# A change to a kernel

A Trainium2 kernel in raw Bass. Each change is traced through the code before it is run; then its result is given, and at the end why.

## The inputs

From the reference program:

~~~python
kernel_name = 'mk_seq_postln_d1_jaxref_r4_b9ac87'
~~~

The reference program's inputs, by name, type and shape:

~~~text
L0_attn_x: float32 [4, 1024, 256]
L0_attn_Wq: float32 [256, 256]
L0_attn_Wk: float32 [256, 256]
L0_attn_Wv: float32 [256, 512]
L0_attn_Wg: float32 [256, 512]
L0_attn_gk_w1: float32 [256, 16]
L0_attn_gk_w2: float32 [16, 256]
L0_attn_gk_b: float32 [256]
L0_attn_Wo: float32 [512, 256]
L0_attn_rms_w: float32 [128]
L0_ffn_w1_w: float32 [1024, 256]
L0_ffn_w1_s: float32 [1024]
L0_ffn_w2_w: float32 [1024, 256]
L0_ffn_w2_s: float32 [1024]
L0_ffn_h1_w: float32 [1024, 1024]
L0_ffn_h1_s: float32 [1024]
L0_ffn_h2_w: float32 [1024, 1024]
L0_ffn_h2_s: float32 [1024]
L0_ffn_w3_w: float32 [256, 1024]
L0_ffn_w3_s: float32 [256]
~~~

## The kernel

This version passes the check below. Parts that the changes do not touch are left out, as marked.

~~~python
import numpy as np
import concourse.bass as bass
from concourse import mybir
from contextlib import ExitStack
F32 = mybir.dt.float32
F32R = mybir.dt.float32r
I32 = mybir.dt.int32
ALU = mybir.AluOpType
ACT = mybir.ActivationFunctionType
AX = mybir.AxisListType.X
P = 128
B, T, D = 4, 1024, 256
H, HK, HV = 4, 64, 128
LR = 16
DV = H * HV
C = 128
NT = T // C
TOK = B * C
KC = D // P
HP = H // 2
G = HP * B
LEVELS = 7
HID = 1024
MC = HID // P
EPS = 1e-5
GATE_NORM = 16.0
NQ = HP * 8
NL = HP * 7
NG = 15
N123 = 2 * KC * HID + MC * D
NH = MC * HID
LOOKS = 4
NCHECK = NT * LOOKS
CW = (N123 + 2 * NH) // NCHECK
def level_masks():
    m = np.zeros((P, LEVELS, 64), np.float32)
    for l in range(LEVELS):
        s = 1 << l
        for col in range(64):
            block = col // s
            m[2 * s * block:2 * s * block + s, l, col] = 1.0
    return m
def build(nc, x, xT, w_attn, w_o, gk1, gk2, gk_b, rms_w, w123, wh1, wh2, s_in, w3_s, consts, level_mask, out):
    ctx = ExitStack()
    with ctx:
        def sem(name):
            return ctx.enter_context(nc.semaphore(name))
        def sb_in(scope):
            return lambda name, shape, dt=F32: scope.enter_context(nc.sbuf_tensor(name, shape, dt))
        sb = sb_in(ctx)
        ps = ctx.enter_context(nc.psum_tensor("ps", [P, 8, 512], F32))
# ... lines 52 to 57 left out
        def x1_tile(t):
            return x1[:, bass.ds(t * (B * D), B * D)]
        def x1_row(t, b):
            return x1[:, bass.ds(t * (B * D) + b * D, D)]
# ... lines 62 to 85 left out
        xs = a_("xs", [P, KC, TOK])
# ... lines 87 to 95 left out
        q2 = a_("q2", [P, G, 2, C])
# ... lines 97 to 123 left out
        tot_at = {l: sum(G * (C >> m) for m in range(1, l)) for l in range(1, LEVELS + 1)}
        def total(l):
            n = C >> l
            if l == 0:
                return decay[:, :, :]
            flat = tot[:, :, :].rearrange("p g c -> p (g c)")
            return flat[:, tot_at[l]:tot_at[l] + G * n].rearrange("p (g n) -> p g n", g=G)
# ... lines 131 to 147 left out
        dw = nc.dram_tensor("dw", [P, N123 + 2 * NH], F32, kind="Internal").ap()
# ... lines 149 to 160 left out
        flag_done = sem("flag_done")
        zeroed = sem("zeroed")
        gk1_split = sem("gk1_split")
        w_split = sem("w_split")
        x_in = sem("x_in")
        xtok_in = sem("xtok_in")
        x_split = sem("x_split")
        g_done = sem("g_done")
        g_out = sem("g_out")
        ln_g = sem("ln_g")
        neg_g = sem("neg_g")
        act_chain = sem("act_chain")
        w_hi = sem("w_hi")
        decay_ready = sem("decay_ready")
        q_ready = sem("q_ready")
        k_ready = sem("k_ready")
        tot_ready = sem("tot_ready")
        qk_ready = sem("qk_ready")
        lev_done = sem("lev_done")
        lev_out = sem("lev_out")
        diag_done = sem("diag_done")
        diag_out = sem("diag_out")
        kt_done = sem("kt_done")
        kt_out = sem("kt_out")
# ... lines 185 to 227 left out
        block = ctx.enter_context(nc.Block())
        passed = {nc.vector.engine: sem("passed_dve"), nc.gpsimd.engine: sem("passed_pool")}
        def wait_alone(eng, semaphore, value):
            eng.wait_ge(semaphore, value)
            eng.sem_inc(passed[eng.engine], 1)
        def g_vg(t, j):
            return t * NG + (7 + j)
        def g_next(t, j):
            return t * NG + (15 + j)
        @block.sync
        def _(sp):
            sp.dma_start(xs[:], xT[0]).then_inc(x_in, 16)
            sp.dma_start(raw_gk1, gk1).then_inc(gates_in, 16)
            sp.dma_start(gk2_sb[:], gk2).then_inc(gates_in, 16)
            sp.dma_start(gkb_sb[:], gk_b).then_inc(gates_in, 16)
            sp.dma_start(raw_attn[:, :, 0:2 * D], w_attn[:, :, 0:2 * D]).then_inc(wqk_in, 16)
            sp.dma_start(raw_attn[:, :, 2 * D:], w_attn[:, :, 2 * D:]).then_inc(wrest_in, 16)
            sp.dma_start(raw_o, w_o).then_inc(wrest_in, 16)
            sp.dma_start(cst[:], consts).then_inc(consts_in, 16)
            sp.dma_start(masks[:], level_mask).then_inc(consts_in, 16)
            sp.dma_start(rms[:], rms_w.partition_broadcast(P)).then_inc(consts_in, 16)
            sp.dma_start(w3s[:], w3_s.partition_broadcast(P)).then_inc(consts_in, 16)
            sp.dma_start(scales[:], s_in).then_inc(consts_in, 16)
            sp.dma_start(dw[:, 0:N123], w123).then_inc(w123_copied, 16)
            sp.wait_ge(w123_copied, 16)
            def stage_piece(t, i, free=True):
                if free:
                    sp.wait_ge(checked, t * LOOKS + i - 1)
                sp.dma_start(stage[:, i % 2, :], dw[:, bass.ds(t * LOOKS * CW + i * CW, CW)]).then_inc(stage_in[i % 2], 16)
            def tile_loads(t, more_x=True, first=False):
                stage_piece(t, 0, free=not first)
                stage_piece(t, 1, free=not first)
                if more_x:
                    sp.wait_ge(x_split, t + 1)
                    sp.dma_start(xs[:], xT[bass.ds(t + 1, 1)].rearrange("o p c n -> (o p) c n")).then_inc(x_in, 16)
                else:
                    stage_piece(t, 2)
                    stage_piece(t, 3)
                if not first:
                    sp.wait_ge(y_out, t * B)
                sp.dma_start(xtok[:], x[:, bass.ds(t * C, C), :].rearrange("b p d -> p b d")).then_inc(xtok_in, 16)
                if more_x:
                    stage_piece(t, 2)
                    stage_piece(t, 3)
            tile_loads(0, first=True)
            sp.dma_start(w123r[:].bitcast(F32), dw[:, 0:N123]).then_inc(w123_in, 16)
            sp.dma_start(dw[:, N123:N123 + NH], wh1).then_inc(wh_copied, 16)
            sp.dma_start(dw[:, N123 + NH:], wh2).then_inc(wh_copied, 16)
            tile_loads(1)
            sp.wait_ge(wh_copied, 32)
            with sp.Fori(2, NT - 1) as t:
                tile_loads(t)
            tile_loads(NT - 1, more_x=False)
            sp.wait_ge(g_done, g_vg(NT - 1, 8))
            sp.wait_ge(lev_out, NT * NL)
            sp.dma_start(wh1r[:].bitcast(F32), dw[:, N123:N123 + NH].rearrange("p (c n) -> p c n", c=MC)).then_inc(wh1_in, 16)
            sp.wait_ge(o_done, NT * B)
            sp.dma_start(wh2r[:].bitcast(F32), dw[:, N123 + NH:].rearrange("p (c n) -> p c n", c=MC)).then_inc(wh2_in, 16)
            with sp.Fori(0, NT) as t:
                sp.wait_ge(y2_ready, t + 1)
                sp.dma_start(out[:, bass.ds(t * C, C), :].rearrange("b p d -> p b d"),
                             x1_tile(t).rearrange("p (b d) -> p b d", b=B)).then_inc(stored, 16)
            sp.wait_ge(stored, 16 * NT)
        @block.tensor
        def _(pe):
            def split_product(dst, pairs):
                n = 3 * len(pairs)
                i = 0
                for w_hi, w_lo, x_h, x_l in pairs:
                    for a, b in ((w_hi, x_h), (w_hi, x_l), (w_lo, x_h)):
                        last = nc.tensor.matmul(dst, a, b, start=i == 0, stop=i == n - 1)
                        i += 1
                return last
            def feature_group(n, j, t_is_first=False):
                if not (t_is_first and j < 3):
                    pe.wait_ge(g_out, n - 2)
                bank = bank_g[j % 3]
# ... lines 305 to 307 left out
                elif j < 3:
                    pe.wait_ge(g_out, n - j + 1)
                    m = j - 1
                    last = nc.tensor.matmul(ps[:, bank, :], gk2_sb[:, m * P:(m + 1) * P], r_sb,
                                            start=True, stop=True)
                else:
                    off = (j - 3) * P
                    last = split_product(ps[:, bank, :], [
# ... lines 316 to 318 left out
            def token_group(t, j):
                pe.wait_ge(g_out, g_vg(t, j) - 2)
                b = j % B
                off = 2 * D if j < B else 4 * D
                last = split_product(ps[:, bank_g[(7 + j) % 3], :], [
                    (x_hi[:, c, b * C:(b + 1) * C], x_lo[:, c, b * C:(b + 1) * C],
                     wa_hi[:, c, off:off + DV], wa_lo[:, c, off:off + DV]) for c in range(KC)])
                last.then_inc(g_done, 1)
            def level(t, l, first=False):
                s = 1 << l
                for hp in range(HP):
                    pe.wait_ge(q_ready, t * NQ + HP * l + hp + 1)
                    if l == 0:
                        pe.wait_ge(g_out, t * NG + 7)
                        if not first:
                            pe.wait_ge(st_out, t * B - 1 + hp)
                    else:
                        pe.wait_ge(k_ready, t * NL + HP * (l - 1) + hp + 1)
                        pe.wait_ge(lev_out, t * NL + HP * (l - 1) + hp + 1)
                    for b in range(B):
                        g = hp * B + b
                        right = q2[:, g, :, :].rearrange("p h (n s) -> p h n s", s=2 * s)[:, :, :, s:2 * s]
                        last = nc.tensor.matmul(ps[:, bank_s[hp], b * C:(b + 1) * C], k[:, g, :], right,
                                                start=True, stop=True)
                    last.then_inc(lev_done, 1)
            def diag(t):
                pe.wait_ge(qk_ready, t + 1)
                for g in range(G):
                    last = nc.tensor.matmul(ps[:, bank_x, 2 * g:2 * g + 2], qk[:, g, :], select,
                                            start=True, stop=True)
                last.then_inc(diag_done, 1)
            def transpose_o(t, b):
                if b == 0:
                    pe.wait_ge(diag_out, t + 2)
                else:
                    pe.wait_ge(ogt_lo_out, t * B + b)
                pe.wait_ge(og_ready, t * B + b + 1)
                for h in range(H):
                    last = nc.tensor.transpose(ps[:, bank_x, h * P:(h + 1) * P],
                                               og[:, b, h * P:(h + 1) * P], ident)
                last.then_inc(ogt_done, 1)
            def project_o(t, b):
                pe.wait_ge(ogt_lo_out, t * B + b + 1)
                if b >= 2:
                    pe.wait_ge(y_out, t * B + b - 1)
                split_product(ps[:, bank_o[b % 2], 0:D], [
                    (ogt_hi[:, h, :], ogt_lo[:, h, :], wo_hi[:, h, :], wo_lo[:, h, :])
                    for h in range(H)]).then_inc(wo_done, 1)
            def transpose_k(t):
                for hp in range(HP):
                    pe.wait_ge(lev_out, t * NL + NL - HP + hp + 1)
                    pe.wait_ge(k_ready, t * NL + NL - HP + hp + 1)
                    for b in range(B):
                        g = hp * B + b
                        last = nc.tensor.transpose(ps[:, bank_s[hp], b * P:(b + 1) * P], k[:, g, :], ident)
                    last.then_inc(kt_done, 1)
            def attend(t, b, first):
                if b == 0:
                    pe.wait_ge(q_ready, t * NQ + NQ)
                    pe.wait_ge(g_out, g_vg(t, 3) + 1)
                    pe.wait_ge(diag_out, t + 1)
                    if first:
                        pe.wait_ge(zeroed, 4)
                    else:
                        pe.wait_ge(y_out, t * B)
                        pe.wait_ge(st_out, t * B)
                if b >= 2:
                    pe.wait_ge(o_out, t * B + b - 1)
                for hp in range(HP):
                    g = hp * B + b
                    for par in range(2):
                        h = 2 * hp + par
                        dst = ps[:, bank_o[b % 2], h * HV:(h + 1) * HV]
                        nc.tensor.matmul(dst, q2[:, g, par, :], state[:, g, par, :], start=True, stop=False)
                        last = nc.tensor.matmul(dst, att[:, g, par, :], v[:, b, h * HV:(h + 1) * HV],
                                                start=False, stop=True)
                last.then_inc(o_done, 1)
            def new_state(t, b):
                pe.wait_ge(kt_out, t * HP + HP)
                if b >= 2:
                    pe.wait_ge(st_out, t * B + b - 1)
                for hp in range(HP):
                    g = hp * B + b
                    last = nc.tensor.matmul(ps[:, bank_s[b % 2], hp * 2 * HV:(hp + 1) * 2 * HV], kt[:, g, :],
                                            v[:, b, hp * 2 * HV:(hp + 1) * 2 * HV], start=True, stop=True)
                last.then_inc(st_done, 1)
            def transpose_x1(src):
                for c in range(KC):
                    for b in range(B):
                        last = nc.tensor.transpose(ps[:, 6 + c, b * C:(b + 1) * C], src(b, c), ident)
                    last.then_inc(tp_done, 1)
            def tile(t, first=False, last=False):
                if first:
                    pe.wait_ge(w_split, 2)
                    pe.wait_ge(consts_in, 5 * 16)
                token_group(t, 0)
                level(t, 0, first)
                diag(t)
                token_group(t, 1)
                level(t, 1)
                token_group(t, 2)
                if not first:
                    transpose_o(t - 1, 0)
                for b in range(3):
                    level(t, 2 + b)
                    if not first:
                        project_o(t - 1, b)
                        transpose_o(t - 1, b + 1)
                    if b < 2:
                        token_group(t, 3 + b)
                level(t, 5)
                if not first:
                    project_o(t - 1, 3)
                token_group(t, 5)
                level(t, 6)
                token_group(t, 6)
                token_group(t, 7)
                if last:
                    pe.wait_ge(lev_out, NT * NL)
                    transpose_x1(lambda b, c: x1[:, b * D + c * P:b * D + (c + 1) * P])
                    for b in range(B):
                        attend(t, b, first)
                    return
                transpose_k(t)
                nxt = lambda j: feature_group(g_next(t, j), j)
                attend(t, 0, first)
                pe.wait_ge(x_split, t + 2)
                nxt(0)
                new_state(t, 0)
                attend(t, 1, first)
                nxt(1)
                nxt(2)
                new_state(t, 1)
                attend(t, 2, first)
                nxt(3)
                new_state(t, 2)
                attend(t, 3, first)
                nxt(4)
                new_state(t, 3)
                nxt(5)
                nxt(6)
# ... lines 460 to 472 left out
            def ffn(exact):
                as_is = (lambda a: a) if exact else (lambda a: a.bitcast(F32))
                def product(dst, w, h_hi, h_lo, m, ready):
                    n = w.shape[1]
                    for c in range(n):
                        ready(c)
                        for half in (h_hi, h_lo):
                            last = nc.tensor.matmul(
                                dst, as_is(w[:, c, m * P:(m + 1) * P]), as_is(half[:, c, :]),
                                start=c == 0 and half is h_hi, stop=c == n - 1 and half is h_lo)
                    return last
                def last_heads(b):
                    pe.wait_ge(og_ready, (NT - 1) * B + b + 1)
                    if b == 0:
                        pe.wait_ge(o_out, NT * B)
                    else:
                        pe.wait_ge(ogt_lo_out, (NT - 1) * B + b)
                    for h in range(H):
                        last = nc.tensor.transpose(ps[:, bank_o[0], h * P:(h + 1) * P],
                                                   og[:, b, h * P:(h + 1) * P], ident)
                    last.then_inc(ogt_done, 1)
                def last_project(b):
                    pe.wait_ge(ogt_lo_out, (NT - 1) * B + b + 1)
                    if b:
                        pe.wait_ge(y_out, (NT - 1) * B + b)
                    split_product(ps[:, bank_o[1], 0:D], [
                        (ogt_hi[:, h, :], ogt_lo[:, h, :], wo_hi[:, h, :], wo_lo[:, h, :])
                        for h in range(H)]).then_inc(wo_done, 1)
                def ffn_tile(t, first=False, last=False):
                    for m in range(MC):
# ... lines 503 to 510 left out
                        def ready(c):
                            if m == 0:
                                pe.wait_ge(tp_lo, t * KC + c + 1)
                        bank = pair_1[m % 3]
                        product(ps[:, bank, :], w1r, x1t_hi, x1t_lo, m, ready)
                        product(ps[:, bank + 1, :], w2r, x1t_hi, x1t_lo, m,
                                lambda c: None).then_inc(f1_done, 1)
                        if first and 3 <= m < 7:
                            last_project(m - 3)
# ... lines 520 to 528 left out
                        def ready(c):
                            if m == 0:
                                pe.wait_ge(lo_ready, t * 3 * MC + c + 1)
# ... lines 532 to 536 left out
                        def ready(c):
                            if m == 0:
                                pe.wait_ge(lo_ready, t * 3 * MC + MC + c + 1)
# ... lines 540 to 570 left out
        def _(act):
            chain = [0]
            def evacuate(n, j, dst, func, **kw):
                act.wait_ge(g_done, n + 1)
                nc.scalar.activation(dst, ps[0:dst.shape[0], bank_g[j % 3], :], func, **kw).then_inc(g_out, 1)
            def half(hp):
                return slice(hp * B, (hp + 1) * B)
            def feature_out(n, j, t=None):
                if j == 0:
                    if t is not None:
                        act.wait_ge(x1_done, t)
                    evacuate(n, j, r_sb, ACT.Copy)
                elif j < 3:
                    evacuate(n, j, gl[:, half(j - 1), :].rearrange("p b c -> p (b c)"), ACT.Identity,
                             bias=gkb_sb[:, j - 1:j])
                elif j < 5:
                    evacuate(n, j, q[:, half(j - 3), :].rearrange("p b c -> p (b c)"), ACT.Copy,
                             scale=HK ** -0.5)
                else:
                    evacuate(n, j, k[:, half(j - 5), :].rearrange("p b c -> p (b c)"), ACT.Copy)
            def softplus(t, n, first=False):
                act.preload_act_table_set("natural_log_exp_and_others")
                act.wait_ge(g_out, n)
                if not first:
                    act.wait_ge(diag_done, t)
                nc.scalar.activation(ex[:], gl[:], ACT.Abs).then_inc(act_chain, 1)
                act.wait_ge(act_chain, t * 2 + 1)
                nc.scalar.activation(ex[:], ex[:], ACT.Exp, scale=-1.0).then_inc(act_chain, 1)
                act.wait_ge(act_chain, t * 2 + 2)
                nc.scalar.activation(ex[:], ex[:], ACT.Ln, bias=1.0).then_inc(ln_g, 1)
            def decays(t):
                act.wait_ge(neg_g, t + 1)
                nc.scalar.activation(decay[:], ex[:], ACT.Exp, scale=1.0 / GATE_NORM).then_inc(decay_ready, 1)
            def hi_o(t, b):
                act.wait_ge(ogt_done, t * B + b + 1)
                nc.scalar.activation(ogt_hi[:].rearrange("p h c -> p (h c)"), ps[:, bank_x, :],
                                     ACT.Copy).then_inc(ogt_hi_out, 1)
            def v_out(t, b):
                evacuate(g_vg(t, b), 7 + b, v[:, b, :], ACT.Copy)
            def gate_out(t, b):
                evacuate(g_vg(t, 4 + b), 11 + b, gate[:, b, :], ACT.Silu)
            def square(t, b):
                act.wait_ge(o_done, t * B + b + 1)
                if b:
                    act.wait_ge(o_out, t * B + b)
                nc.scalar.activation(sq[:], ps[:, bank_o[b % 2], :], ACT.Square).then_inc(sq_done, 1)
            def x1_hi(t):
                for c in range(KC):
                    act.wait_ge(tp_done, t * KC + c + 1)
                    nc.scalar.activation(x1t_hi[:, c, :], ps[:, 6 + c, :], ACT.Copy).then_inc(tp_hi, 1)
            def root_heads(t):
                act.wait_ge(rms_in, t + 1)
                nc.scalar.activation(sroot, smean, ACT.Sqrt).then_inc(rms_root, 1)
            def normed_heads(t):
                act.wait_ge(rrms_done, t + 1)
                for b in range(B):
                    for h in range(H):
                        o_h = og[:, b, h * HV:(h + 1) * HV]
                        op = nc.scalar.activation(o_h, o_h, ACT.Copy, scale=rrms[:, b * H + h:b * H + h + 1])
                    op.then_inc(og_ready, 1)
            def round_piece(t, i, first=False):
                act.wait_ge(stage_in[i % 2], t * (LOOKS // 2 * 16) + (i // 2 + 1) * 16)
                if not first:
                    act.wait_ge(checked, t * LOOKS + i)
                nc.scalar.activation(rounded[:], stage[:, i % 2, :], ACT.Copy).then_inc(rounded_done, 1)
            def tile(t, first=False, last=False):
                v_out(t, 0)
                if not first:
                    root_heads(t - 1)
                    normed_heads(t - 1)
                v_out(t, 1)
                if last:
                    round_piece(t, 0)
                v_out(t, 2)
                if not first:
                    hi_o(t - 1, 0)
                for b in range(1, 4):
                    if not first:
                        hi_o(t - 1, b)
                    if b < 3:
                        (v_out if b == 1 else gate_out)(t, 3 if b == 1 else 0)
                    if last:
                        round_piece(t, b)
                if not last:
                    round_piece(t, 0, first)
                for b in range(1, 4):
                    gate_out(t, b)
                if not first:
                    act.wait_ge(ln_in, t)
                    nc.scalar.activation(sdev, vare, ACT.Sqrt).then_inc(ln_root, 1)
                if last:
                    x1_hi(0)
                    for b in range(B):
                        square(t, b)
                    return
                for hp in range(HP):
                    act.wait_ge(kt_done, t * HP + hp + 1)
                    nc.scalar.activation(kt[:, half(hp), :].rearrange("p b c -> p (b c)"),
                                         ps[:, bank_s[hp], :], ACT.Copy).then_inc(kt_out, 1)
                nxt = lambda j: feature_out(g_next(t, j), j, None if first else t)
                square(t, 0)
                nxt(0)
                round_piece(t, 1)
                square(t, 1)
                round_piece(t, 2)
                nxt(1)
                nxt(2)
                softplus(t + 1, g_next(t, 3))
                round_piece(t, 3)
                square(t, 2)
                nxt(3)
                decays(t + 1)
                square(t, 3)
                nxt(4)
                nxt(5)
                nxt(6)
            act.wait_ge(gates_in, 3 * 16)
            for j in range(3):
                feature_out(j, j)
            softplus(0, 3, first=True)
            for j in range(3, 7):
                feature_out(j, j)
            decays(0)
            tile(0, first=True)
            with act.Fori(1, NT - 1) as t:
                tile(t)
            tile(NT - 1, last=True)
            def hi_part(t, m):
                act.wait_ge(ha_ready, t * MC + m + 1)
                nc.scalar.activation(ha_hi[:, m, :], hf[:, m % 2, :], ACT.Copy).then_inc(hi1_ready, 1)
            def gelu(t, layer, m):
                j = layer * MC + m
                act.wait_ge(f23_done, t * 2 * MC + (j - MC) + 1)
                act.wait_ge(lo_ready, t * 3 * MC + j - 1)
                nc.scalar.activation(hf[:, m % 2, :], ps[:, m % 4, :], ACT.Gelu,
                                     scale=scales[:, layer + 1, m:m + 1]).then_inc(gelu_done, 1)
            def last_heads_hi(b):
                act.wait_ge(ogt_done, (NT - 1) * B + b + 1)
                nc.scalar.activation(ogt_hi[:].rearrange("p h c -> p (h c)"), ps[:, bank_o[0], :],
                                     ACT.Copy).then_inc(ogt_hi_out, 1)
            def root_y2(n):
                act.wait_ge(ln2_in, n)
                nc.scalar.activation(sdev, vare, ACT.Sqrt).then_inc(ln2_root, 1)
            def ffn_tile(t, first=False, last=False):
                for m in range(MC):
                    if first and 3 <= m < 7:
                        last_heads_hi(m - 3)
                    act.wait_ge(f1_done, t * MC + m + 1)
                    if not (first and m < 2):
                        act.wait_ge(ha_ready, t * MC + m - 1)
                    nc.scalar.activation(sil[:, m % 2, :], ps[:, pair_1[m % 3], :], ACT.Silu,
# ... lines 722 to 725 left out
                if first:
                    act.wait_ge(ln_in, NT)
                    nc.scalar.activation(sdev, vare, ACT.Sqrt).then_inc(ln_root, 1)
                else:
                    root_y2(t)
                for m in range(MC):
# ... lines 732 to 743 left out
        def _(dve):
            def split_x(t):
                dve.wait_ge(x_in, t * 16 + 16)
                nc.vector.tensor_copy(x_hi[:], xs[:]).then_inc(xh_done, 1)
                dve.wait_ge(xh_done, t + 1)
                nc.vector.tensor_tensor(x_lo[:], xs[:], x_hi[:].bitcast(F32), ALU.subtract).then_inc(x_split, 1)
            def start_q(t, hp, n_q):
                dve.wait_ge(g_out, n_q)
                dve.wait_ge(decay_ready, t + 1)
                for par in range(2):
                    rows, gs = slice(par * HK, (par + 1) * HK), slice(hp * B, (hp + 1) * B)
                    op = nc.vector.tensor_tensor(q2[rows, gs, par, :], q[rows, gs, :], decay[rows, gs, :],
                                                 ALU.mult)
                op.then_inc(q_ready, 1)
            def level(t, l, first=False):
                s = 1 << l
                n = C // (2 * s)
                for hp in range(HP):
                    gs = slice(hp * B, (hp + 1) * B)
                    dve.wait_ge(lev_done, t * NL + HP * l + hp + 1)
                    dve.wait_ge(q_ready, t * NQ + HP * l + hp + 1)
                    if l or hp or not first:
                        dve.wait_ge(lev_out, t * NL + HP * l + hp)
                    if l == 1:
                        dve.wait_ge(diag_out, t + 1)
                    if l:
                        dve.wait_ge(tot_ready, t * LEVELS + l)
                    for par in range(2):
                        rows = slice(par * HK, (par + 1) * HK)
                        left = total(l)[rows, gs].rearrange("p g (n two) -> p g n two", two=2)[:, :, :, 0:1]
                        right = q2[rows, gs, par, :].rearrange("p g (n s) -> p g n s", s=2 * s)[:, :, :, s:2 * s]
                        op = nc.vector.tensor_tensor(right, right, left.to_broadcast([HK, B, n, s]), ALU.mult)
                    op.then_inc(q_ready, 1)
                    dst = att[:, gs, :, :].rearrange("p g h (n s) -> p (g h) n s", s=2 * s)[:, :, :, s:2 * s]
                    src = ps[:, bank_s[hp], :].rearrange("p (g n s) -> p g n s", n=n, s=s)
                    msk = masks[:, l, :].bitcast(I32).rearrange("p (o n s) -> p o n s", o=1, s=s)
                    nc.vector.copy_predicated(dst, msk.to_broadcast([P, 2 * B, n, s]), src).then_inc(lev_out, 1)
            def diagonal(t):
                dve.wait_ge(lev_out, t * NL + HP)
                wait_alone(dve, diag_done, t + 1)
                src = ps[:, bank_x, 0:2 * G].rearrange("p (g o) -> p g o", o=1)
                msk = ident.bitcast(I32).rearrange("p (o c) -> p o c", o=1)
                nc.vector.copy_predicated(att[:].rearrange("p g h c -> p (g h) c"),
                                          msk.to_broadcast([P, 2 * G, C]),
                                          src.to_broadcast([P, 2 * G, C])).then_inc(diag_out, 1)
            def inverse_roots(t):
                dve.wait_ge(rms_root, t + 1)
                nc.vector.reciprocal(rrms, sroot).then_inc(rrms_done, 1)
            def normed_heads(t):
                dve.wait_ge(rrms_done, t + 1)
                for b in range(B):
                    o_h = og[:, b, :].rearrange("p (h n) -> p h n", h=H)
                    sc = rrms[:, b * H:(b + 1) * H].rearrange("p (h o) -> p h o", o=1)
                    nc.vector.tensor_tensor(o_h, o_h, sc.to_broadcast([P, H, HV]), ALU.mult).then_inc(og_ready, 1)
            def lo_o(t, b):
                dve.wait_ge(ogt_hi_out, t * B + b + 1)
                nc.vector.tensor_tensor(ogt_lo[:].rearrange("p h c -> p (h c)"), ps[:, bank_x, :],
                                        ogt_hi[:].bitcast(F32).rearrange("p h c -> p (h c)"),
                                        ALU.subtract).then_inc(ogt_lo_out, 1)
            def residual(t, b, bank=None):
                if b == 0:
                    dve.wait_ge(xtok_in, t * 16 + 16)
                dve.wait_ge(wo_done, t * B + b + 1)
                bank = bank_o[b % 2] if bank is None else bank
                nc.vector.tensor_tensor(y[:, b, :], ps[:, bank, 0:D], xtok[:, b, :],
                                        ALU.add).then_inc(y_out, 1)
                dve.wait_ge(y_out, t * B + b + 1)
                nc.vector.bn_stats(stats[:, b, :], y[:, b, :]).then_inc(st_stats, 1)
                wait_alone(dve, st_stats, t * B + b + 1)
                nc.vector.bn_aggr(mv[:, b, :], stats[:, b, :]).then_inc(st_aggr, 1)
            def var_eps(n_aggr, done):
                dve.wait_ge(st_aggr, n_aggr)
                nc.vector.tensor_scalar(vare, mv[:, :, 1:2].rearrange("p b o -> p (b o)"), EPS, None,
                                        ALU.add).then_inc(done, 1)
            def norm_rows(src, dst, n_root, root, last_sem, n_rstd):
                dve.wait_ge(root, n_root)
                nc.vector.reciprocal(rstd, sdev).then_inc(rstd_done, 1)
                dve.wait_ge(rstd_done, n_rstd)
                for b in range(B):
                    op = nc.vector.tensor_scalar(dst(b), src(b), mv[:, b, 0:1], rstd[:, b:b + 1],
                                                 ALU.subtract, ALU.mult)
                op.then_inc(last_sem, 1)
            def finish_x1(t):
                norm_rows(lambda b: y[:, b, :], lambda b: x1_row(t, b), t + 1, ln_root, x1_done, t + 1)
            def neg_gate(t):
                dve.wait_ge(ln_g, t + 1)
                nc.vector.scalar_tensor_tensor(ex[:], gl[:], 0.0, ex[:], ALU.min, ALU.subtract).then_inc(neg_g, 1)
            def heads_out(t, b):
                dve.wait_ge(gw_ready, t * B + b + 1)
                dve.wait_ge(sq_done, t * B + b + 1)
                nc.vector.tensor_tensor(og[:, b, :], ps[:, bank_o[b % 2], :], gate[:, b, :], ALU.mult)
                nc.vector.tensor_reduce(ssum[:, b * H:(b + 1) * H], sq[:].rearrange("p (h n) -> p h n", h=H),
                                        AX, ALU.add).then_inc(o_out, 1)
            def state_out(t, b):
                dve.wait_ge(st_done, t * B + b + 1)
                if b == 0:
                    dve.wait_ge(tot_ready, t * LEVELS + LEVELS)
                for hp in range(HP):
                    g = hp * B + b
# ... lines 843 to 849 left out
            def head_means(t):
                dve.wait_ge(o_out, t * B + B)
                nc.vector.tensor_scalar(smean, ssum, 1.0 / HV, EPS, ALU.mult, ALU.add).then_inc(rms_in, 1)
            def x1_lo(t):
                for c in range(KC):
                    dve.wait_ge(tp_hi, t * KC + c + 1)
                    nc.vector.tensor_tensor(x1t_lo[:, c, :], ps[:, 6 + c, :], x1t_hi[:, c, :].bitcast(F32),
                                            ALU.subtract).then_inc(tp_lo, 1)
            def flag():
                dve.wait_ge(checked, NCHECK)
                nc.vector.tensor_reduce(flag_p, unequal, AX, ALU.max).then_inc(flag_local, 1)
                dve.wait_ge(flag_all, 1)
                nc.vector.tensor_scalar(flag_i[:], flag_f, 0.0, None, ALU.is_gt).then_inc(flag_done, 1)
            def look(t, i):
                dve.wait_ge(rounded_done, t * LOOKS + i + 1)
                nc.vector.scalar_tensor_tensor(rounded[:].bitcast(F32), stage[:, i % 2, :], 1.0,
                                               rounded[:].bitcast(F32), ALU.mult, ALU.not_equal,
                                               accum_out=unequal[:, bass.ds(t * LOOKS + i, 1)]).then_inc(checked, 1)
            def tile(t, first=False, last=False):
                if not first:
                    inverse_roots(t - 1)
                level(t, 0, first)
                diagonal(t)
                level(t, 1)
                if last:
                    look(t, 0)
                if not first:
                    lo_o(t - 1, 0)
                for b in range(3):
                    level(t, 2 + b)
                    if not first:
                        residual(t - 1, b)
                        lo_o(t - 1, b + 1)
                    if last:
                        look(t, b + 1)
                level(t, 5)
                if not last:
                    look(t, 0)
                if not first:
                    residual(t - 1, 3)
                    var_eps(t * B, ln_in)
                level(t, 6)
                if last:
                    flag()
                else:
                    dve.wait_ge(g_done, g_vg(t, 8))
                    split_x(t + 1)
                if not first:
                    finish_x1(t - 1)
                if last:
                    x1_lo(0)
                    for b in range(B):
                        heads_out(t, b)
                    head_means(t)
                    return
                heads_out(t, 0)
                state_out(t, 0)
                look(t, 1)
                heads_out(t, 1)
                state_out(t, 1)
                look(t, 2)
                neg_gate(t + 1)
                look(t, 3)
                heads_out(t, 2)
                state_out(t, 2)
                dve.wait_ge(o_done, t * B + B)
                start_q(t + 1, 0, g_next(t, 4))
                state_out(t, 3)
                start_q(t + 1, 1, g_next(t, 5))
                heads_out(t, 3)
                head_means(t)
            split_x(0)
            dve.wait_ge(gates_in, 3 * 16)
            dve.wait_ge(zeroed, 4)
            nc.vector.tensor_copy(gk1_hi[:, :, 0:LR], raw_gk1).then_inc(gk1_split, 1)
            dve.wait_ge(gk1_split, 1)
            nc.vector.tensor_tensor(gk1_lo[:, :, 0:LR], raw_gk1, gk1_hi[:, :, 0:LR].bitcast(F32),
                                    ALU.subtract).then_inc(gk1_split, 1)
            dve.wait_ge(wqk_in, 16)
            nc.vector.tensor_copy(wa_hi[:, :, 0:2 * D], raw_attn[:, :, 0:2 * D]).then_inc(w_hi, 1)
            dve.wait_ge(w_hi, 1)
            nc.vector.tensor_tensor(wa_lo[:, :, 0:2 * D], raw_attn[:, :, 0:2 * D],
                                    wa_hi[:, :, 0:2 * D].bitcast(F32), ALU.subtract).then_inc(w_split, 1)
            dve.wait_ge(wrest_in, 32)
            nc.vector.tensor_copy(wa_hi[:, :, 2 * D:], raw_attn[:, :, 2 * D:]).then_inc(w_hi, 1)
            nc.vector.tensor_copy(wo_hi[:], raw_o).then_inc(w_hi, 1)
            dve.wait_ge(w_hi, 3)
            nc.vector.tensor_tensor(wa_lo[:, :, 2 * D:], raw_attn[:, :, 2 * D:],
                                    wa_hi[:, :, 2 * D:].bitcast(F32), ALU.subtract)
            nc.vector.tensor_tensor(wo_lo[:], raw_o, wo_hi[:].bitcast(F32), ALU.subtract).then_inc(w_split, 1)
            neg_gate(0)
            start_q(0, 0, 4)
            start_q(0, 1, 5)
            dve.wait_ge(consts_in, 5 * 16)
            tile(0, first=True)
            with dve.Fori(1, NT - 1) as t:
                tile(t)
            tile(NT - 1, last=True)
            def lo_part(t, layer, m):
                dst = (ha_lo, hb_lo, ha_lo)[layer]
                hi = (ha_hi, hb_hi, ha_hi)[layer]
                if layer == 0:
                    dve.wait_ge(hi1_ready, t * MC + m + 1)
                else:
                    n = t * 2 * MC + (layer - 1) * MC + m + 1
                    dve.wait_ge(gelu_done, n)
                    nc.vector.tensor_copy(hi[:, m, :], hf[:, m % 2, :]).then_inc(hi23_ready, 1)
                    dve.wait_ge(hi23_ready, n)
                nc.vector.tensor_tensor(dst[:, m, :], hf[:, m % 2, :], hi[:, m, :].bitcast(F32),
                                        ALU.subtract).then_inc(lo_ready, 1)
            def last_heads_lo(b):
                dve.wait_ge(ogt_hi_out, (NT - 1) * B + b + 1)
                nc.vector.tensor_tensor(ogt_lo[:].rearrange("p h c -> p (h c)"), ps[:, bank_o[0], :],
                                        ogt_hi[:].bitcast(F32).rearrange("p h c -> p (h c)"),
                                        ALU.subtract).then_inc(ogt_lo_out, 1)
            def norm_y2(t):
                norm_rows(lambda b: xcur[:, b, :], lambda b: x1_row(t, b), t + 1, ln2_root, y2_ready, t + (NT + 1))
            def ffn_tile(t, first=False, last=False):
                if first:
                    inverse_roots(NT - 1)
                    normed_heads(NT - 1)
                for m in range(MC):
                    if first and m >= 4:
                        residual(NT - 1, m - 4, bank_o[1])
                    if first and 3 <= m < 7:
                        last_heads_lo(m - 3)
                    dve.wait_ge(sil_done, t * MC + m + 1)
                    if m >= 2 or not first:
                        dve.wait_ge(lo_ready, t * 3 * MC + m - 1)
                    nc.vector.scalar_tensor_tensor(hf[:, m % 2, :], ps[:, pair_1[m % 3] + 1, :],
                                                   scales[:, 1, m:m + 1], sil[:, m % 2, :], ALU.mult,
                                                   ALU.mult).then_inc(ha_ready, 1)
                    if m:
                        lo_part(t, 0, m - 1)
# ... lines 984 to 995 left out
                for b in range(B):
                    dve.wait_ge(f4_done, t * B + b + 1)
                    nc.vector.tensor_tensor(xcur[:, b, :], ps[:, 4 + b % 2, 0:D], w3s[:], ALU.mult).then_inc(f4_out, 1)
                    dve.wait_ge(f4_out, t * B + b + 1)
                    nc.vector.tensor_tensor(xcur[:, b, :], xcur[:, b, :], x1_row(t, b), ALU.add).then_inc(res2, 1)
# ... lines 1001 to 1009 left out
            norm_y2(NT - 1)
        @block.gpsimd
        def _(pool):
            nc.gpsimd.memset(gk1_hi[:].bitcast(F32), 0.0)
            nc.gpsimd.memset(gk1_lo[:].bitcast(F32), 0.0).then_inc(zeroed, 1)
            nc.gpsimd.memset(q2[:], 0.0).then_inc(zeroed, 1)
            nc.gpsimd.memset(att[:], 0.0).then_inc(zeroed, 1)
            nc.gpsimd.memset(state[:], 0.0).then_inc(zeroed, 1)
            pool.wait_ge(consts_in, 5 * 16)
            def totals(t, l):
                if l == 1:
                    pool.wait_ge(decay_ready, t + 1)
                else:
                    pool.wait_ge(tot_ready, t * LEVELS + (l - 1))
                pairs = total(l - 1).rearrange("p g (n two) -> p g n two", two=2)
                dst = total(l).rearrange("p g (n o) -> p g n o", o=1)
                nc.gpsimd.tensor_tensor(dst, pairs[:, :, :, 0:1], pairs[:, :, :, 1:2],
                                        ALU.mult).then_inc(tot_ready, 1)
            def level(t, l):
                s = 1 << l
                n = C // (2 * s)
                right = total(l).rearrange("p g (n two) -> p g n two", two=2)[:, :, :, 1:2]
                left = k[:].rearrange("p g (n s) -> p g n s", s=2 * s)[:, :, :, 0:s]
                for hp in range(HP):
                    gs = slice(hp * B, (hp + 1) * B)
                    pool.wait_ge(lev_done, t * NL + HP * l + hp + 1)
                    if l:
                        pool.wait_ge(k_ready, t * NL + HP * (l - 1) + hp + 1)
                        pool.wait_ge(tot_ready, t * LEVELS + l)
                    else:
                        pool.wait_ge(qk_ready, t + 1)
                    nc.gpsimd.tensor_tensor(left[:, gs], left[:, gs], right[:, gs].to_broadcast([P, B, n, s]),
                                            ALU.mult).then_inc(k_ready, 1)
            def tile(t, last=False):
                totals(t, 1)
                pool.wait_ge(g_out, t * NG + 7)
                pool.wait_ge(decay_ready, t + 1)
                nc.gpsimd.tensor_tensor(qk[:], q[:], k[:], ALU.mult).then_inc(qk_ready, 1)
                for l in range(LEVELS - last):
                    level(t, l)
                    if l + 2 <= LEVELS - last:
                        totals(t, l + 2)
                if last:
                    pool.wait_ge(flag_local, 1)
                    nc.gpsimd.partition_all_reduce(flag_f, flag_p, P, bass.bass_isa.ReduceOp.max).then_inc(flag_all, 1)
                for b in range(B):
                    pool.wait_ge(g_out, g_vg(t, 4 + b) + 1)
                    g_h = gate[:, b, :].rearrange("p (h n) -> p h n", h=H)
                    w_h = rms[:].rearrange("p (o n) -> p o n", o=1)
                    nc.gpsimd.tensor_tensor(g_h, g_h, w_h.to_broadcast([P, H, HV]), ALU.mult).then_inc(gw_ready, 1)
            with pool.Fori(0, NT - 1) as t:
                tile(t)
            tile(NT - 1, last=True)
            def copy_x1(t):
                nc.gpsimd.tensor_copy(xcur[:].rearrange("p b d -> p (b d)"), x1_tile(t)).then_inc(xcur_ready, 1)
            wait_alone(pool, x1_done, 2)
            copy_x1(1)
            with pool.Fori(2, NT) as t:
                wait_alone(pool, y2_ready, t - 1)
                copy_x1(t)
_OUTS = [((B, T, D), "float32")]
def kernel(**inputs):
    import concourse.bacc as _bacc
    from concourse.bass_utils import run_bass_kernel_spmd as _run
    a = {n: np.ascontiguousarray(v) for n, v in inputs.items()}
    def rows(w, chunks):
        return w.reshape(chunks, P, -1).transpose(1, 0, 2)
    x = a["L0_attn_x"]
    attn = rows(np.concatenate([a["L0_attn_Wq"], a["L0_attn_Wk"], a["L0_attn_Wv"], a["L0_attn_Wg"]], axis=1), KC)
    flat = lambda w: w.reshape(P, -1)
    consts = np.zeros((P, P + 2), np.float32)
    consts[:, :P] = np.eye(P, dtype=np.float32)
    consts[:HK, -2] = 1.0
    consts[HK:, -1] = 1.0
    sent = {
        "x": x,
        "xT": x.reshape(B, NT, C, KC, P).transpose(1, 4, 3, 0, 2).reshape(NT, P, KC, TOK),
        "w_attn": attn,
        "w_o": rows(a["L0_attn_Wo"], H),
# ... lines 1089 to 1103 left out
    for name, v in sent.items():
        v = np.ascontiguousarray(v)
        arrays[f"in_{name}"] = v
        args.append(nc.dram_tensor(f"in_{name}", v.shape, mybir.dt.from_np(v.dtype), kind="ExternalInput").ap())
    for i, (shape, dtype) in enumerate(_OUTS):
        args.append(nc.dram_tensor(f"out_{i}", shape, mybir.dt.from_np(np.dtype(dtype)), kind="ExternalOutput").ap())
# ... lines 1110 to 1113 left out
~~~

## The check

Each version is built for the chip and then run in the instruction-level simulator with its race detector on. The run must end, and the outputs must be finite and agree with the reference within bounds. A version can fail by a data race, a semaphore race, a deadlock, NaN or inf, wrong values, a read of memory that it has not written, or a refusal by the build. The simulator fills memory that was never written with NaN and refuses most reads of bytes that still belong to an earlier tile.

## Change 1, to the kernel above

~~~diff
--- before.py
+++ after.py
@@ -24,8 +24,8 @@
 MC = HID // P
 EPS = 1e-5
 GATE_NORM = 16.0
-NQ = HP * 8
-NL = HP * 7
+NQ = 1 + LEVELS
+NL = HP * LEVELS
 NG = 15
 N123 = 2 * KC * HID + MC * D
 NH = MC * HID
@@ -172,7 +172,7 @@
         act_chain = sem("act_chain")
         w_hi = sem("w_hi")
         decay_ready = sem("decay_ready")
-        q_ready = sem("q_ready")
+        q_ready = [sem("q_ready0"), sem("q_ready1")]
         k_ready = sem("k_ready")
         tot_ready = sem("tot_ready")
         qk_ready = sem("qk_ready")
@@ -236,10 +236,10 @@
             return t * NG + (15 + j)
         @block.sync
         def _(sp):
-            sp.dma_start(xs[:], xT[0]).then_inc(x_in, 16)
             sp.dma_start(raw_gk1, gk1).then_inc(gates_in, 16)
             sp.dma_start(gk2_sb[:], gk2).then_inc(gates_in, 16)
             sp.dma_start(gkb_sb[:], gk_b).then_inc(gates_in, 16)
+            sp.dma_start(xs[:], xT[0]).then_inc(x_in, 16)
             sp.dma_start(raw_attn[:, :, 0:2 * D], w_attn[:, :, 0:2 * D]).then_inc(wqk_in, 16)
             sp.dma_start(raw_attn[:, :, 2 * D:], w_attn[:, :, 2 * D:]).then_inc(wrest_in, 16)
             sp.dma_start(raw_o, w_o).then_inc(wrest_in, 16)
@@ -327,7 +327,7 @@
             def level(t, l, first=False):
                 s = 1 << l
                 for hp in range(HP):
-                    pe.wait_ge(q_ready, t * NQ + HP * l + hp + 1)
+                    pe.wait_ge(q_ready[hp], t * NQ + l + 1)
                     if l == 0:
                         pe.wait_ge(g_out, t * NG + 7)
                         if not first:
@@ -374,7 +374,8 @@
                     last.then_inc(kt_done, 1)
             def attend(t, b, first):
                 if b == 0:
-                    pe.wait_ge(q_ready, t * NQ + NQ)
+                    pe.wait_ge(q_ready[0], t * NQ + NQ)
+                    pe.wait_ge(q_ready[1], t * NQ + NQ)
                     pe.wait_ge(g_out, g_vg(t, 3) + 1)
                     pe.wait_ge(diag_out, t + 1)
                     if first:
@@ -688,9 +689,11 @@
             for j in range(3):
                 feature_out(j, j)
             softplus(0, 3, first=True)
-            for j in range(3, 7):
-                feature_out(j, j)
+            feature_out(3, 3)
+            feature_out(4, 4)
             decays(0)
+            feature_out(5, 5)
+            feature_out(6, 6)
             tile(0, first=True)
             with act.Fori(1, NT - 1) as t:
                 tile(t)
@@ -754,26 +757,32 @@
                     rows, gs = slice(par * HK, (par + 1) * HK), slice(hp * B, (hp + 1) * B)
                     op = nc.vector.tensor_tensor(q2[rows, gs, par, :], q[rows, gs, :], decay[rows, gs, :],
                                                  ALU.mult)
-                op.then_inc(q_ready, 1)
+                op.then_inc(q_ready[hp], 1)
+            def raise_q(t, l):
+                s = 1 << l
+                n = C // (2 * s)
+                dve.wait_ge(q_ready[0], t * NQ + l + 1)
+                if l:
+                    dve.wait_ge(tot_ready, t * LEVELS + l)
+                for par in range(2):
+                    rows, gs = slice(par * HK, (par + 1) * HK), slice(0, B)
+                    left = total(l)[rows, gs].rearrange("p g (n two) -> p g n two", two=2)[:, :, :, 0:1]
+                    right = q2[rows, gs, par, :].rearrange("p g (n s) -> p g n s", s=2 * s)[:, :, :, s:2 * s]
+                    op = nc.vector.tensor_tensor(right, right, left.to_broadcast([HK, B, n, s]), ALU.mult)
+                op.then_inc(q_ready[0], 1)
             def level(t, l, first=False):
                 s = 1 << l
                 n = C // (2 * s)
                 for hp in range(HP):
                     gs = slice(hp * B, (hp + 1) * B)
-                    dve.wait_ge(lev_done, t * NL + HP * l + hp + 1)
-                    dve.wait_ge(q_ready, t * NQ + HP * l + hp + 1)
+                    wait = dve.wait_ge if hp == 0 else lambda semaphore, n: wait_alone(dve, semaphore, n)
+                    wait(lev_done, t * NL + HP * l + hp + 1)
                     if l or hp or not first:
-                        dve.wait_ge(lev_out, t * NL + HP * l + hp)
-                    if l == 1:
+                        wait(lev_out, t * NL + HP * l + hp)
+                    if l == 1 and hp == 0:
                         dve.wait_ge(diag_out, t + 1)
-                    if l:
-                        dve.wait_ge(tot_ready, t * LEVELS + l)
-                    for par in range(2):
-                        rows = slice(par * HK, (par + 1) * HK)
-                        left = total(l)[rows, gs].rearrange("p g (n two) -> p g n two", two=2)[:, :, :, 0:1]
-                        right = q2[rows, gs, par, :].rearrange("p g (n s) -> p g n s", s=2 * s)[:, :, :, s:2 * s]
-                        op = nc.vector.tensor_tensor(right, right, left.to_broadcast([HK, B, n, s]), ALU.mult)
-                    op.then_inc(q_ready, 1)
+                    if hp == 0:
+                        raise_q(t, l)
                     dst = att[:, gs, :, :].rearrange("p g h (n s) -> p (g h) n s", s=2 * s)[:, :, :, s:2 * s]
                     src = ps[:, bank_s[hp], :].rearrange("p (g n s) -> p g n s", n=n, s=s)
                     msk = masks[:, l, :].bitcast(I32).rearrange("p (o n s) -> p o n s", o=1, s=s)
@@ -918,13 +927,13 @@
                 start_q(t + 1, 1, g_next(t, 5))
                 heads_out(t, 3)
                 head_means(t)
-            split_x(0)
             dve.wait_ge(gates_in, 3 * 16)
-            dve.wait_ge(zeroed, 4)
+            dve.wait_ge(zeroed, 1)
             nc.vector.tensor_copy(gk1_hi[:, :, 0:LR], raw_gk1).then_inc(gk1_split, 1)
             dve.wait_ge(gk1_split, 1)
             nc.vector.tensor_tensor(gk1_lo[:, :, 0:LR], raw_gk1, gk1_hi[:, :, 0:LR].bitcast(F32),
                                     ALU.subtract).then_inc(gk1_split, 1)
+            split_x(0)
             dve.wait_ge(wqk_in, 16)
             nc.vector.tensor_copy(wa_hi[:, :, 0:2 * D], raw_attn[:, :, 0:2 * D]).then_inc(w_hi, 1)
             dve.wait_ge(w_hi, 1)
@@ -938,6 +947,7 @@
                                     wa_hi[:, :, 2 * D:].bitcast(F32), ALU.subtract)
             nc.vector.tensor_tensor(wo_lo[:], raw_o, wo_hi[:].bitcast(F32), ALU.subtract).then_inc(w_split, 1)
             neg_gate(0)
+            dve.wait_ge(zeroed, 4)
             start_q(0, 0, 4)
             start_q(0, 1, 5)
             dve.wait_ge(consts_in, 5 * 16)
@@ -1025,28 +1035,39 @@
                 dst = total(l).rearrange("p g (n o) -> p g n o", o=1)
                 nc.gpsimd.tensor_tensor(dst, pairs[:, :, :, 0:1], pairs[:, :, :, 1:2],
                                         ALU.mult).then_inc(tot_ready, 1)
-            def level(t, l):
+            def level(t, l, last):
                 s = 1 << l
                 n = C // (2 * s)
-                right = total(l).rearrange("p g (n two) -> p g n two", two=2)[:, :, :, 1:2]
-                left = k[:].rearrange("p g (n s) -> p g n s", s=2 * s)[:, :, :, 0:s]
+                halves = total(l).rearrange("p g (n two) -> p g n two", two=2)
+                k_left = k[:].rearrange("p g (n s) -> p g n s", s=2 * s)[:, :, :, 0:s]
                 for hp in range(HP):
                     gs = slice(hp * B, (hp + 1) * B)
                     pool.wait_ge(lev_done, t * NL + HP * l + hp + 1)
                     if l:
-                        pool.wait_ge(k_ready, t * NL + HP * (l - 1) + hp + 1)
                         pool.wait_ge(tot_ready, t * LEVELS + l)
                     else:
                         pool.wait_ge(qk_ready, t + 1)
-                    nc.gpsimd.tensor_tensor(left[:, gs], left[:, gs], right[:, gs].to_broadcast([P, B, n, s]),
+                    if hp == 1:
+                        pool.wait_ge(q_ready[1], t * NQ + l + 1)
+                        for par in range(2):
+                            rows = slice(par * HK, (par + 1) * HK)
+                            q_right = q2[rows, gs, par, :].rearrange("p g (n s) -> p g n s", s=2 * s)[:, :, :, s:2 * s]
+                            op = nc.gpsimd.tensor_tensor(q_right, q_right, halves[rows, gs, :, 0:1].to_broadcast([HK, B, n, s]),
+                                                         ALU.mult)
+                        op.then_inc(q_ready[1], 1)
+                    if last and l == LEVELS - 1:
+                        continue
+                    if l:
+                        pool.wait_ge(k_ready, t * NL + HP * (l - 1) + hp + 1)
+                    nc.gpsimd.tensor_tensor(k_left[:, gs], k_left[:, gs], halves[:, gs, :, 1:2].to_broadcast([P, B, n, s]),
                                             ALU.mult).then_inc(k_ready, 1)
             def tile(t, last=False):
                 totals(t, 1)
                 pool.wait_ge(g_out, t * NG + 7)
                 pool.wait_ge(decay_ready, t + 1)
                 nc.gpsimd.tensor_tensor(qk[:], q[:], k[:], ALU.mult).then_inc(qk_ready, 1)
-                for l in range(LEVELS - last):
-                    level(t, l)
+                for l in range(LEVELS):
+                    level(t, l, last)
                     if l + 2 <= LEVELS - last:
                         totals(t, l + 2)
                 if last:
~~~

### Trace

1. Hunks in order.
- Constants: `NQ` goes from 16 to 8; `NL` stays 14.
- `q_ready` becomes two semaphores, one per `hp`.
- SP: the `xs` load moves behind the three `gates_in` loads.
- PE `level` and `attend`: waits on `q_ready[hp]`.
- ACT prologue: `decays(0)` moves ahead of `feature_out(5, 5)` and `feature_out(6, 6)`.
- DVE: `start_q` increments `q_ready[hp]`; `raise_q` scales `q2` groups 0..3 only; `level` uses `wait_alone` for hp 1 and drops the hp 1 waits on `q_ready`, `diag_out`, `tot_ready`.
- DVE prologue: `zeroed` wait lowered to 1, `split_x(0)` moved later, `zeroed` 4 before `start_q(0, 0, 4)`.
- Pool `level`: scales `q2` groups 4..7, runs all 7 levels on the last tile, skips the `k` update at l=6 there. The `totals` condition `l + 2 <= LEVELS - last` is unchanged.

2. `q_ready` counts. Per tile, `q_ready[0]` gets 1 from `start_q` and 7 from `raise_q`: 8 = `NQ`. `q_ready[1]` gets 1 from `start_q` on DVE and 7 from Pool. Tile 0: PE level 0 waits 1, level 6 waits 7, `attend` waits 8. Tile 7: 57 up to 63, then 64, which needs Pool's level 6 on the last tile; `range(LEVELS)` supplies it before the `continue`.

3. Can two engines' increments of `q_ready[1]` be confused? `start_q(t + 1, 1, ...)` follows `dve.wait_ge(o_done, t * B + B)`; `o_done` comes from `attend`, which waited `q_ready[1] >= 8t+8`. So DVE's increment to 8t+9 follows Pool's seven. Pool's increment at level l follows `pool.wait_ge(q_ready[1], t * NQ + l + 1)`, so each value has one source.

4. Pool's in-place write of `q2[rows, 4:8, par, :]` against PE's read. PE level l, hp 1 reads the right halves and increments `lev_done` to 14t+2l+2 on its last matmul; Pool waits exactly `t * NL + HP * l + hp + 1`. The Trainium skill, "PSUM — Partial Sum Buffer", states that matmuls complete in program order, so the last one's increment covers all four. PE's next read waits `q_ready[1] >= 8t+l+2`. The two `par` ops write disjoint rows (0..63, 64..127) and the increment sits on the second; both are on one strictly FIFO queue, as with the two-op `start_q` on DVE. Level l+1 rewrites overlapping columns only after the `q_ready[1]` wait, which holds the Q7 cores behind the producer's completion.

5. Pool's read of `halves[rows, gs, :, 0:1]`. At l=0 this is `decay`; `pool.wait_ge(decay_ready, t + 1)` precedes it in `tile`. For l>0, `tot_ready >= 7t+l`. Tile 0: `totals` 1 first, then 2..7 after levels 0..5, giving 7 increments. Tile 7: 1, then 2..6 after levels 0..4, reaching 55. Level 6 waits 49+6 = 55, which is met. Level 6 needs no `total(7)`.

6. Overwrite of `decay` by `decays(t + 1)` against Pool's new level-0 read. ACT runs `act.wait_ge(kt_done, ...)` earlier in the same tile; `transpose_k` waited `k_ready >= 14t+14`, incremented by Pool's level-6 `k` op, which follows a Pool wait on `q_ready[1] >= 8t+7`. That wait covers the level-0 `q2` op. Overwrite of `tot` by `totals(t + 1, 1)`: it waits `decay_ready >= t+2`; `decays(t + 1)` follows `square(t, 2)`, whose `o_done` follows `attend`'s waits on both `q_ready` at 8t+8. All readers of `tot` on DVE and Pool are complete by then.

7. Operands on Pool: `q2`, `decay`, `tot` are SBUF, no PSUM. Both inputs and the output start at partition 0 or 64 with 64 rows. `q_right` has shape [64, 4, n, s], and the broadcast is [HK, B, n, s]; l=0 gives n=64, s=1, l=6 gives n=1, s=64. The `k` op beside it has the same three free dims. The dtype of `q2` is the default F32, which Pool also memsets. Whether Pool restricts a start partition of 64: the Trainium skill does not say; each core serves its own 16 partitions.

8. DVE `level`, hp 1, now holds only `copy_predicated` into `att[:, 4:8]` from `bank_s[1]`. It waits `lev_done >= 14t+2l+2` and `lev_out >= 14t+2l+1`. At l=1 the `diag_out` wait was passed at hp 0 on the same engine, before `raise_q`, so the write-after-write against `diagonal` stays ordered. At t=0, l=0, hp 1 the `lev_out` wait is 1, met by hp 0's copy. `wait_alone` uses `passed[nc.vector.engine]`, already defined. The lambda parameter `n` is local to the lambda, so `n = C // (2 * s)` is unchanged for `src`.

9. `k_ready` waits in Pool moved below the `q2` ops, still directly before the `k` op. Counts: 14 per tile, 12 on tile 7, ending at 110; PE level 6 hp 1 on tile 7 waits 98+10+2 = 110, met.

10. Deadlock check on tile 7. Pool level 6 waits `lev_done` 111 and 112. PE level 6 needs `q_ready[1] >= 63` (Pool level 5), `k_ready` 110 and `lev_out` 110, none depending on Pool level 6. Pool then waits `flag_local`, given by DVE's `flag()` after its level 6, then multiplies the gates. PE's `attend` waits 64 from Pool, issued before the `flag_local` wait. No cycle forms.

11. `zeroed`. The memset of `gk1_hi` carries no increment; the `gk1_lo` memset gives 1, then `q2` 2, `att` 3, `state` 4. Does value 1 cover `gk1_hi`? The Trainium skill, "TensorE: Matmul & The Clock Gate", gives GPSIMD as strict FIFO per Q7, and "GPSIMD Engine Reference" says an instruction completes when all eight cores are done; each core did its share of the first memset before the second. So the second's completion covers both, and value 1 comes from the `gk1_lo` memset first. `q2` and `att` are first touched on DVE after `dve.wait_ge(zeroed, 4)`. PE's prologue reading of `gk1_hi` and `x_hi` is in left-out lines; both `gk1_split` and `x_split` keep their counts.

12. ACT prologue. `decays(0)` waits `neg_g >= 1`; `neg_gate(0)` on DVE needs `ln_g` and the weight loads only, none behind `feature_out(5, 5)`. PE's group 6 waits `g_out >= 4`, given before `decays(0)`. `g_out` increments keep their order, and `start_q(0, 1, 5)` is met by `feature_out(4, 4)`. The SP reorder touches separate semaphores.

13. Weighing. No count mismatch, cycle or unordered access was found. The riskiest new access is Pool's in-place write of `q2` groups 4..7, closed by `pool.wait_ge(lev_done, t * NL + HP * l + hp + 1)` and `pool.wait_ge(q_ready[1], t * NQ + l + 1)`. Residual risk lies in the build's handling of the new Pool operands and in `zeroed >= 1`. The version is expected to pass.

Verdict before the run: it passes the check (chance of passing: 80 in 100).

### Result

The version failed with a data race.

~~~text
RaceCondition: Serialization hazard (Pool instruction with Q7 core 4 reading SBUF partitions 64-79 then Pool instruction with Q7 core 0 reading SBUF partitions 64-79): the earlier instruction is Pool instruction #13 and engine Pool is only synchronized with Pool instructions through #12 when the current instruction issues; two Q7 cores both reading, or both writing, the same 16 SBUF partitions at the same time can corrupt data and hang the Pool engine (seen on trn2 hardware). Make the Pool engine wait for the earlier instruction's completion before it issues the current one.
Earlier instruction:
I-6470 :  PL TensorTensor wait:S[qk_ready]>=R[Pool_tmp_6453] out=[dt.float32@k_set:[[1024, 128], [2, 256]]] in=[dt.float32@k_set:[[1024, 128], [2, 256]], dt.float32@decay_set+1:[[1024, 128], [2, 256]]] op=AluOpType.mult  update:S[k_ready]++1
Current instruction:
I-6481 :  PL TensorTensor out=[dt.float32@q2_set+132225:[[2048, 64], [256, 4], [2, 64]]] in=[dt.float32@q2_set+132225:[[2048, 64], [256, 4], [2, 64]], dt.float32@decay_set+66048:[[1024, 64], [2, 256]]] op=AluOpType.mult  update:S[q_ready1]++1
~~~

## Trying a fix

The message pairs I-6470, the level-0 `k` multiply of hp 0 over 128 partitions, with I-6481, the new `q2` multiply for `par` 1. Cores are counted from an operand's start partition, so partitions 64-79 belong to core 4 in the first and core 0 in the second. The `q_ready[1]` wait comes from `start_q` and does not cover instruction #13. The fault came with `rows = slice(par * HK, (par + 1) * HK)` on Pool; the hp 1 `k` multiply after it meets the same mismatch, at every level. A repair must wait on both sides or keep one mapping. Full rows keep it: `memset` zeroed all of `q2`, and `start_q` fills only each parity's own rows, so the extra rows multiply zero by finite factors.

~~~diff
--- before.py
+++ after.py
@@ -1051,7 +1051,6 @@
                         pool.wait_ge(q_ready[1], t * NQ + l + 1)
                         for par in range(2):
-                            rows = slice(par * HK, (par + 1) * HK)
-                            q_right = q2[rows, gs, par, :].rearrange("p g (n s) -> p g n s", s=2 * s)[:, :, :, s:2 * s]
-                            op = nc.gpsimd.tensor_tensor(q_right, q_right, halves[rows, gs, :, 0:1].to_broadcast([HK, B, n, s]),
+                            q_right = q2[:, gs, par, :].rearrange("p g (n s) -> p g n s", s=2 * s)[:, :, :, s:2 * s]
+                            op = nc.gpsimd.tensor_tensor(q_right, q_right, halves[:, gs, :, 0:1].to_broadcast([P, B, n, s]),
                                                          ALU.mult)
                         op.then_inc(q_ready[1], 1)
~~~

Both `q2` multiplies now start at partition 0 over 128 partitions, like the `k` and `totals` multiplies, so each core keeps its own 16 partitions. The added rows hold zero and are written between the same `lev_done` and `q_ready[1]` waits that guard the live rows; `decay` and `tot` are filled on all rows. Counts and space stay unchanged. The remaining risk is a second fault hidden by this early stop, in the moved prologue or the split counts. Chance of passing: 86 in 100.

The patched version passed the check.

The run confirms that full-row `q2` multiplies clear the hazard and bring no second fault in the simulator; it was not run on a chip. The patch cures the fault by removing the mismatch, and adds no wait. It keeps hp 1's `q2` work on Pool and gives up only the half-row operands. "at every level" is too wide: on the last tile, `continue` skips the `k` multiply at level 6.

## Why change 1 failed

The deciding rule comes from the message: two Q7 cores must not both read, or both write, the same 16 partitions at once, whatever the tensors.

Before the change, the printed Pool `tensor_tensor` ops all took the whole partition axis, so each core kept to the same partitions from one op to the next and needed no completion wait for this rule.

The message says the hazard was seen on trn2; a chip was not run.

The trace in hindsight. Step 7 reached the place and closed it with "each core serves its own 16 partitions". It assumed that the native mapping holds for an op starting at partition 64, and asked only about legality. That assumption is false for a Pool compute operand, whose cores are counted from its start partition. Step 7 compared the new op with the `k` op beside it only by free dims; no step asked whether the hp 0 `k` update is complete when the new op issues. The code showed the only printed Pool `tensor_tensor` op off partition 0, with no wait on that level's hp 0 `k` update before it.

Step 4 called Pool "one strictly FIFO queue, as with the two-op `start_q` on DVE"; Pool is FIFO per Q7 core only. The step's conclusion that the increment on the second `par` op covers the first is not at fault: the patched version keeps that form and passed. Step 13 repeated the miss: it found no unordered access and left the new Pool operands to the build. The two waits that it named do not cover that level's hp 0 `k` update.

Step 6's "All readers of `tot` on DVE and Pool are complete by then" is too wide: `state_out(t, 3)`, likely a reader of `total(7)` (its body is left out), can still be pending on DVE. Nothing turns on it, since `totals(t + 1, 1)` writes only the `total(1)` slice. Step 12's "`ln_g` and the weight loads only" omits the waits on `gates_in`, `zeroed` and `x_in` ahead of `neg_gate(0)`; none of them is behind `feature_out(5, 5)`.

The counts in steps 2, 5, 9 and 10 recount correctly. The `zeroed` wait of step 11 also stands in the patched version, which passed.

To carry over. When a change leaves Pool compute ops with different start partitions, check that a completion wait or an explicit drain separates any two that both read, or both write, the same partitions through different cores, even in other tensors. Ops whose operands start at the same partition keep one mapping and need no wait for this rule. In this run the simulator gave partitions 64-79 to core 0 for a slice that starts at 64, and to core 4 for a 128-partition op.
